# A change to a kernel

A Trainium2 kernel in raw Bass. Each change is traced through the code before it is run; then its result is given, and at the end why.

## The inputs

From the reference program:

~~~python
kernel_name = 'mk_adaln_ffn_d2_seqx_r8_7aae25'
~~~

The reference program's inputs, by name, type and shape:

~~~text
x: float32 [32, 32, 512]
condB_codebook: float32 [32]
itok_B_0_23: int32 [32]
L0_cond_weight: float32 [512, 512]
L0_cond_scale_log: float32 [512, 4, 1]
L0_cond_lora_A: float32 [64, 512]
L0_cond_lora_B: float32 [512, 64]
L0_ffn_weight_q4: int32 [8192, 16]
L0_ffn_weight_scale: float32 [8192, 1]
L0_ffn_bias: float32 [512]
L1_cond_W: float32 [512, 512]
L1_cond_b: float32 [512]
L1_cond_lora_As: float32 [32, 512, 16]
L1_cond_lora_Bs: float32 [32, 16, 512]
L1_ffn_W_gate: float16 [1792, 512]
L1_ffn_W_up: float16 [1792, 512]
L1_ffn_W_down: float16 [512, 1792]
~~~

## The kernel

This version passes the check below. Parts that the changes do not touch are left out, as marked.

~~~python
from contextlib import ExitStack
import concourse.bass as bass
from concourse import mybir
F32 = mybir.dt.float32
F32R = mybir.dt.float32r
F16 = mybir.dt.float16
I32 = mybir.dt.int32
ALU = mybir.AluOpType
ACT = mybir.ActivationFunctionType
AX_X = mybir.AxisListType.X
P = 128
T = 1024
D = 512
KT = D // P
NH = 2
N = T // NH
CODES = 32
CG = 4
RANK0 = 64
LORA0 = 32.0 / 64.0
GRP = 32
R1 = 16
LORA1 = 32.0 / 16.0
SLOTS = 32
B = 32
TB = T // B
GB = P // R1
NG = B // GB
TG = GB * TB
M = 1792
MT = M // P
C_ID = 0
C_BM = C_ID + P
C_TRI = C_BM + TG
C_IOTA = C_TRI + CODES
C_RMOD = C_IOTA + CODES
C_N = C_RMOD + 1
def build_program(nc, a, out):
    ctx = ExitStack()
    with ctx:
        def sb(name, shape, dt, stack=ctx):
            return stack.enter_context(nc.sbuf_tensor(name, shape, dt))
        def sem(name):
            return ctx.enter_context(nc.semaphore(name))
        con = sb("con", [P, C_N], F32)
        ones = sb("ones", [CODES, P], F32)
        codes_in = sb("codes_in", [P, CODES], F32)
        half = sb("half", [P, CODES], F32)
        code = sb("code", [P, CODES], F32)
        absc = sb("absc", [P, CODES], F32)
        peak = sb("peak", [P, 1], F32)
# ... lines 52 to 59 left out
        bound_c = sb("bound_c", [CODES, 1], F32)
        place = sb("place", [CODES, 2 * CODES], F32)
        jump = sb("jump", [P, 2 * CODES], F32)
        njump = sb("njump", [P, 1], I32)
        slog = sb("slog", [P, KT * CG], F32)
        scale = sb("scale", [P, KT * CG], F32)
        rscale = sb("rscale", [P, KT * CG], F32)
        bias0 = sb("bias0", [P, KT], F32)
        bias1 = sb("bias1", [P, KT], F32)
        slot = sb("slot", [P, NG], I32)
# ... lines 70 to 73 left out
        wu_raw = sb("wu_raw", [P, KT, M], F16)
        w1_hi = sb("w1_hi", [P, KT, D], F32R)
        w1_lo = sb("w1_lo", [P, KT, D], F32R)
        ad_hi = sb("ad_hi", [P, KT, D], F32R)
        ad_lo = sb("ad_lo", [P, KT, D], F32R)
        bd_hi = sb("bd_hi", [P, NG, D], F32R)
        bd_lo = sb("bd_lo", [P, NG, D], F32R)
        def zone(name, size, *uses):
            got = []
            for use in uses:
                with ExitStack() as part:
                    got.append([sb(n, s, d, part) for n, s, d in use])
            sb(name, [P, size], F32)
            return got
        (w0, q, w2t, w01), (wc_hi, wc_lo, wd_raw), (gu_w, d_w) = zone(
            "zone_l0", 4 * KT * D,
            [("w0", [P, KT, D], F32), ("q", [P, KT, D], F32), ("w2t", [P, KT, D], F32), ("w01", [P, KT, D], F32)],
            [("wc_hi", [P, KT, D], F32R), ("wc_lo", [P, KT, D], F32R), ("wd_raw", [P, MT, D], F16)],
            [("gu_w", [P, 2, 2, KT, P], F32R), ("d_w", [P, 2, D], F32R)])
        (_, q4, s2, lev, lora_a, lora_b), (x_hi, x_lo), (c_hi, c_lo) = zone(
            "zone_x", 2 * KT * T,
            [("beside_x_hi", [P, KT, T], F32), ("q4", [P, 2, D], I32), ("s2", [P, 2, D], F32),
             ("lev", [P, 2, D], I32), ("lora_a", [RANK0, D], F32), ("lora_b", [RANK0, D], F32)],
            [("x_hi", [P, KT, T], F32R), ("x_lo", [P, KT, T], F32R)],
            [("c_hi", [P, KT, T], F32R), ("c_lo", [P, KT, T], F32R)])
        ((w1_raw, ad_raw, bd_raw, ad_t), (x1_hi, x1_lo), (h, h_hi, h_lo, gact)) = zone(
# ... lines 100 to 102 left out
            [("x1_hi", [P, KT, T], F32R), ("x1_lo", [P, KT, T], F32R)],
            [("h", [P, 2, N], F32), ("h_hi", [P, 2, N], F32R), ("h_lo", [P, 2, N], F32R),
             ("gact", [P, 2, N], F32)])
        hit = sb("hit", [P, D], F32)
        ad_m = sb("ad_m", [P, 2 * TG], F32)
        ad_mhi = sb("ad_mhi", [P, 2 * TG], F32R)
        ad_mlo = sb("ad_mlo", [P, 2 * TG], F32R)
        bank = [ctx.enter_context(nc.psum_tensor(f"bank{i}", [P, N], F32)) for i in range(8)]
        delta, wc = bank[0:4], bank[4:8]
        codes_in_ready, con_in, slog_in, lora_in, q4_in, s2_in = (sem(n) for n in (
            "codes_in_ready", "con_in", "slog_in", "lora_in", "q4_in", "s2_in"))
        w0_in = [sem(f"w0_in{i}") for i in range(KT)]
        x_in = [sem(f"x_in{i}") for i in range(KT)]
        w1_in, slot_in, bias_in, gate_up_in, down_in = (sem(n) for n in (
            "w1_in", "slot_in", "bias_in", "gate_up_in", "down_in"))
        ad_in = [sem(f"ad_in{i}") for i in range(NG)]
        bd_in = [sem(f"bd_in{i}") for i in range(NG)]
        stored = sem("stored")
        names = ("tiny", "ones_set", "scale_made", "lora_scaled", "delta_made", "place_made", "jump_made",
                 "levels", "levels_used", "pool_step", "w2t_made", "quant", "w01_made", "row_made", "adt_psum",
                 "adt_made", "x_hi_made", "x_lo_made", "w1_hi_made", "w1_lo_made", "bd_hi_made", "bd_lo_made",
                 "ad_hi_made", "ad_lo_made", "wc_done", "wc_hi_made", "wc_lo_made", "x1_done", "x1_made",
                 "x1_hi_made", "x1_lo_made", "low_done", "ad_m_made", "ad_mhi_made", "ad_mlo_made", "c_done",
                 "c_hi_made", "c_lo_made", "gu_w_made", "d_w_made", "gate_done", "up_done", "gact_made",
                 "h_made", "h_hi_made", "h_lo_made", "down_done", "out_made", "jump_read", "summed")
        s = {n: sem(n) for n in names}
        block = ctx.enter_context(nc.Block())
        @block.sync
        def _(sp):
            sp.dma_start(codes_in[:, :], a["codebook"].to_broadcast([P, CODES])).then_inc(codes_in_ready, 16)
            sp.dma_start(slog[:, :], a["slog"]).then_inc(slog_in, 16)
            sp.dma_start(lora_b[:, :], a["lora_b"]).then_inc(lora_in, 16)
            sp.dma_start(lora_a[:, :], a["lora_a"]).then_inc(lora_in, 16)
            sp.dma_start(con[:, :], a["con"]).then_inc(con_in, 16)
            for t in range(KT):
                sp.dma_start(w0[:, t, :], a["w0"][t]).then_inc(w0_in[t], 16)
                if t == 0:
                    sp.dma_start(slot[:, :], a["slot"]).then_inc(slot_in, 16)
                    sp.dma_start(q4[:, :, :], a["q4"].rearrange("(w p) n -> p w n", p=P)).then_inc(q4_in, 16)
                    for w in range(2):
                        src = a["s2"][w * 8:(w + 1) * 8, :].unsqueeze(1).to_broadcast([8, 16, D])
                        sp.dma_start(s2[:, w, :], src).then_inc(s2_in, 16)
            for k in range(KT):
                sp.dma_start(x[:, k, :], a["x"][k * P:(k + 1) * P, :]).then_inc(x_in[k], 16)
            sp.dma_start(w1_raw[:, :, :], a["w1"].rearrange("(k p) n -> p k n", p=P)).then_inc(w1_in, 16)
            sp.dma_start(bias0[:, :], a["bias0"]).then_inc(bias_in, 16)
            sp.dma_start(bias1[:, :], a["bias1"]).then_inc(bias_in, 16)
            sp.dma_start(wg_raw[:, :, :], a["wg"].rearrange("(k p) m -> p k m", p=P)).then_inc(gate_up_in, 16)
            sp.dma_start(wu_raw[:, :, :], a["wu"].rearrange("(k p) m -> p k m", p=P)).then_inc(gate_up_in, 16)
            sp.wait_ge(s["wc_done"], KT)
            sp.dma_start(wd_raw[:, :, :], a["wd"].rearrange("(t p) n -> p t n", p=P)).then_inc(down_in, 16)
            for i in range(NH * KT):
                n, m = i // KT, i % KT
                sp.wait_ge(s["out_made"], i + 1)
                sp.dma_start(out[m * P:(m + 1) * P, n * N:(n + 1) * N], x[:, m, n * N:(n + 1) * N]).then_inc(stored, 16)
            sp.wait_ge(stored, 16 * NH * KT)
        @block.gpsimd
        def _(pool):
            pool.wait_ge(lora_in, 32)
            pool.tensor_scalar(lora_b[:, :], lora_b[:, :], LORA0, None, ALU.mult).then_inc(s["lora_scaled"], 1)
            for g in range(NG):
                pool.wait_ge(s["row_made"], 1)
                pool.indirect_dma_start(ad_raw[:, g, :], None, a["lora1_a"],
                                        bass.IndirectOffsetOnAxis(ap=row[:, g:g + 1], axis=0)).then_inc(ad_in[g], 16)
            done = 0
            pool.wait_ge(s2_in, 32)
            pool.tensor_scalar(s2[:, :, :], s2[:, :, :], 1.0 / 15.0, None, ALU.mult).then_inc(s["pool_step"], 1)
            done += 1
            for t in range(KT):
                pool.wait_ge(s["levels"], t + 1)
                pool.tensor_scalar(w2t[:, t, :], lev[:, t % 2, :], 2.0, -15.0, ALU.mult, ALU.add
                                   ).then_inc(s["levels_used"], 1)
                pool.wait_ge(s["levels_used"], t + 1)
                pool.wait_ge(s["pool_step"], 1)
                pool.tensor_tensor(w2t[:, t, :], w2t[:, t, :], s2[:, t // 2, :], ALU.mult).then_inc(s["w2t_made"], 1)
            for g in range(NG):
                pool.indirect_dma_start(bd_raw[:, g, :], None, a["lora1_b"],
                                        bass.IndirectOffsetOnAxis(ap=row[:, g:g + 1], axis=0)).then_inc(bd_in[g], 16)
            pool.wait_ge(s["w2t_made"], KT)
            pool.wait_ge(s["delta_made"], KT)
            for k in range(KT):
                pool.wait_ge(s["x_hi_made"], k + 1)
                pool.tensor_tensor(x_lo[:, k, :], x[:, k, :], x_hi[:, k, :].bitcast(F32), ALU.subtract
                                   ).then_inc(s["x_lo_made"], 1)
            for k in range(KT):
                pool.wait_ge(s["ad_hi_made"], k + 1)
                pool.tensor_tensor(ad_lo[:, k, :], ad_t[:, k, :], ad_hi[:, k, :].bitcast(F32), ALU.subtract
                                   ).then_inc(s["ad_lo_made"], 1)
            for k in range(KT):
                pool.wait_ge(s["w1_hi_made"], k + 1)
                pool.tensor_tensor(w1_lo[:, k, :], w1_raw[:, k, :], w1_hi[:, k, :].bitcast(F32), ALU.subtract
                                   ).then_inc(s["w1_lo_made"], 1)
            for g in range(NG):
                pool.wait_ge(s["bd_hi_made"], g + 1)
                pool.tensor_tensor(bd_lo[:, g, :], bd_raw[:, g, :], bd_hi[:, g, :].bitcast(F32), ALU.subtract
                                   ).then_inc(s["bd_lo_made"], 1)
        @block.scalar
        def _(act):
            act.wait_ge(slog_in, 16)
            act.activation(scale[:, :], slog[:, :], ACT.Exp).then_inc(s["scale_made"], 1)
            for k in range(KT):
                act.wait_ge(x_in[k], 16)
                act.activation(x_hi[:, k, :], x[:, k, :], ACT.Copy).then_inc(s["x_hi_made"], 1)
            for k in range(KT):
                act.wait_ge(s["adt_psum"], k + 1)
                act.activation(ad_t[:, k, :], wc[k][:, :], ACT.Copy).then_inc(s["adt_made"], 1)
                act.wait_ge(s["adt_made"], k + 1)
                act.activation(ad_hi[:, k, :], ad_t[:, k, :], ACT.Copy).then_inc(s["ad_hi_made"], 1)
            act.wait_ge(w1_in, 16)
            for k in range(KT):
                act.activation(w1_hi[:, k, :], w1_raw[:, k, :], ACT.Copy).then_inc(s["w1_hi_made"], 1)
            for g in range(NG):
                act.wait_ge(bd_in[g], 16)
                act.activation(bd_hi[:, g, :], bd_raw[:, g, :], ACT.Copy).then_inc(s["bd_hi_made"], 1)
            for k in range(KT):
                act.wait_ge(s["wc_done"], k + 1)
                if k == 0:
                    act.wait_ge(s["quant"], KT)
                act.activation(wc_hi[:, k, :], wc[k][:, :], ACT.Copy).then_inc(s["wc_hi_made"], 1)
            act.wait_ge(s["w1_lo_made"], KT)
            act.wait_ge(s["ad_lo_made"], KT)
            act.wait_ge(s["bd_lo_made"], NG)
            def x1_high(i):
                n, m = i // KT, i % KT
                act.wait_ge(s["x1_made"], i + 1)
                act.activation(x1_hi[:, m, n * N:(n + 1) * N], x[:, m, n * N:(n + 1) * N], ACT.Copy
                               ).then_inc(s["x1_hi_made"], 1)
            def low_high(n):
                act.wait_ge(s["ad_m_made"], n + 1)
                if n:
                    act.wait_ge(s["c_done"], KT)
                act.activation(ad_mhi[:, :], ad_m[:, :], ACT.Copy).then_inc(s["ad_mhi_made"], 1)
            def c_high(i):
                n, m = i // KT, i % KT
                act.wait_ge(s["c_done"], i + 1)
                act.activation(c_hi[:, m, n * N:(n + 1) * N], bank[KT * n + m][:, :], ACT.Identity,
                               bias=bias1[:, m:m + 1]).then_inc(s["c_hi_made"], 1)
# ... lines 240 to 246 left out
            act.wait_ge(gate_up_in, 32)
            def gate_weights(u, col, first=False):
                if not first:
                    act.wait_ge(s["gate_done"], u - 1)
                act.activation(gu_w[:, slot_of(u), 0, :, :], wg_raw[:, :, bass.ds(col, P)], ACT.Copy
                               ).then_inc(s["gu_w_made"], 1)
            def up_weights(u, col, first=False):
                if not first:
                    act.wait_ge(s["up_done"], u - 1)
                act.activation(gu_w[:, slot_of(u), 1, :, :], wu_raw[:, :, bass.ds(col, P)], ACT.Copy
                               ).then_inc(s["gu_w_made"], 1)
            def slot_of(u):
                return par[0]
# ... lines 260 to 266 left out
            def hidden(u, col2, parity, more=True):
# ... lines 268 to 275 left out
                if not (isinstance(u, int) and u < 2):
                    act.wait_ge(s["down_done"], u - 1)
                act.activation(h_hi[:, parity, :], h[:, parity, :], ACT.Copy).then_inc(s["h_hi_made"], 1)
                if more:
                    up_weights(u + 2, col2)
# ... lines 281 to 291 left out
        def _(dve):
            steps = [0]
            def link(ins):
                steps[0] += 1
                ins.then_inc(s["tiny"], 1)
                dve.wait_ge(s["tiny"], steps[0])
            dve.memset(ones[:, :], 1.0).then_inc(s["ones_set"], 1)
            dve.memset(bound[:, 0:1], -2.0)
            dve.memset(bound[:, CODES:CODES + 1], 2.0)
# ... lines 301 to 307 left out
            link(dve.reciprocal(rpeak[:, :], peak[:, :]))
            dve.tensor_scalar(code[:, :], codes_in[:, :], rpeak[:, 0:1], None, ALU.mult)
            link(dve.tensor_scalar(half[:, :], codes_in[:, :], rpeak[:, 0:1], 0.5, ALU.mult, ALU.mult))
            dve.tensor_tensor(step[:, 0:CODES - 1], code[:, 1:CODES], code[:, 0:CODES - 1], ALU.subtract)
            link(dve.tensor_tensor(bound[:, 1:CODES], half[:, 0:CODES - 1], half[:, 1:CODES], ALU.add))
            d = CODES // 4
            while d:
# ... lines 315 to 317 left out
                d //= 2
            link(dve.tensor_tensor(fresh[:, 0:CODES - 1], bound[:, 1:CODES], bound[:, 0:CODES - 1], ALU.is_gt))
            link(dve.tensor_reduce(peak[:, :], fresh[:, :], AX_X, ALU.add))
            dve.tensor_scalar(njump[:, :], peak[:, :], -1.0, 1.0, ALU.add, ALU.max)
            link(dve.tensor_tensor(fbound[:, :], bound[:, 1:CODES + 1], fresh[:, :], ALU.mult))
            dve.wait_ge(con_in, 16)
            for i, (col, src, mask) in enumerate(((rank, fresh, C_TRI), (step_c, step, C_ID), (bound_c, fbound, C_ID))):
                ins = dve.scalar_tensor_tensor(out=pick[:, i, :], in0=src[0:CODES, :], scalar=1.0,
# ... lines 326 to 330 left out
            dve.tensor_scalar(place[:, CODES:2 * CODES], iota, rank[:, 0:1], step_c[:, 0:1], ALU.is_equal,
                              ALU.mult).then_inc(s["place_made"], 1)
            dve.wait_ge(slot_in, 16)
            link(dve.tensor_scalar(row_f[:, :], slot[:, :], float(R1), con[:, C_RMOD:C_RMOD + 1], ALU.mult, ALU.add))
            dve.tensor_copy(row[:, :], row_f[:, :]).then_inc(s["row_made"], 1)
            dve.wait_ge(s["scale_made"], 1)
            link(dve.reciprocal(rscale[:, :], scale[:, :]))
            dve.wait_ge(s["jump_made"], 1)
            dve.tensor_copy(jump[:, :], bank[7][:, 0:2 * CODES]).then_inc(s["jump_read"], 1)
            dve.wait_ge(s["jump_read"], 1)
            dve.wait_ge(q4_in, 16)
            def levels(t):
                if t >= 2:
                    dve.wait_ge(s["levels_used"], t - 1)
                w, high = t // 2, t % 2
                if high:
                    dve.tensor_scalar(lev[:, t % 2, :], q4[:, w, :], 4, 15, ALU.logical_shift_right,
                                      ALU.bitwise_and).then_inc(s["levels"], 1)
                else:
                    dve.tensor_scalar(lev[:, t % 2, :], q4[:, w, :], 15, None, ALU.bitwise_and
                                      ).then_inc(s["levels"], 1)
            levels(0)
            levels(1)
            more = dve.value_load(njump[0:1, 0:1], min_val=1, max_val=CODES - 2)
            for t in range(KT):
                dve.wait_ge(w0_in[t], 16)
                dve.wait_ge(s["delta_made"], t + 1)
                link(dve.tensor_tensor(q[:, t, :], w0[:, t, :], delta[t][:, :], ALU.add))
                rs = rscale[:, t * CG:(t + 1) * CG].unsqueeze(2).to_broadcast([P, CG, P])
                sc = scale[:, t * CG:(t + 1) * CG].unsqueeze(2).to_broadcast([P, CG, P])
                q3 = q[:, t, :].rearrange("p (g n) -> p g n", g=CG)
                w3 = w01[:, t, :].rearrange("p (g n) -> p g n", g=CG)
                link(dve.tensor_tensor(q3, q3, rs, ALU.mult))
                link(dve.tensor_scalar(w01[:, t, :], q[:, t, :], jump[:, 0:1], jump[:, CODES:CODES + 1],
                                       ALU.is_gt, ALU.mult))
                with dve.Fori(0, more) as j:
                    before = more * (2 * t) + 2 * j
                    dve.tensor_scalar(hit[:, :], q[:, t, :], jump[:, bass.ds(j + 1, 1)],
                                      jump[:, bass.ds(j + CODES + 1, 1)],
                                      ALU.is_gt, ALU.mult).then_inc(s["summed"], 1)
                    dve.wait_ge(s["summed"], before + 1)
                    dve.tensor_tensor(w01[:, t, :], w01[:, t, :], hit[:, :], ALU.add).then_inc(s["summed"], 1)
                    dve.wait_ge(s["summed"], before + 2)
                link(dve.scalar_tensor_tensor(out=w3, in0=w3, scalar=code[:, 0:1], in1=sc, op0=ALU.add, op1=ALU.mult))
                dve.tensor_tensor(w01[:, t, :], w01[:, t, :], delta[t][:, :], ALU.add).then_inc(s["quant"], 1)
                if t + 2 < KT:
                    levels(t + 2)
            for k in range(KT):
                dve.wait_ge(s["wc_hi_made"], k + 1)
                if k == 0:
                    dve.wait_ge(s["quant"], KT)
                dve.tensor_tensor(wc_lo[:, k, :], wc[k][:, :], wc_hi[:, k, :].bitcast(F32), ALU.subtract
                                  ).then_inc(s["wc_lo_made"], 1)
            def x1_sum(i):
                n, m = i // KT, i % KT
                at = x[:, m, n * N:(n + 1) * N]
                dve.wait_ge(s["x1_done"], i + 1)
                dve.scalar_tensor_tensor(out=at, in0=bank[KT * n + m][:, :], scalar=bias0[:, m:m + 1], in1=at,
                                         op0=ALU.add, op1=ALU.add).then_inc(s["x1_made"], 1)
            def x1_low(i):
                n, m = i // KT, i % KT
                dve.wait_ge(s["x1_hi_made"], i + 1)
                dve.tensor_tensor(x1_lo[:, m, n * N:(n + 1) * N], x[:, m, n * N:(n + 1) * N],
                                  x1_hi[:, m, n * N:(n + 1) * N].bitcast(F32), ALU.subtract).then_inc(s["x1_lo_made"], 1)
            def low_mask(n):
                dve.wait_ge(s["low_done"], n + 1)
                if n:
                    dve.wait_ge(s["ad_mlo_made"], 1)
                mask = con[:, C_BM:C_BM + TG].unsqueeze(1).to_broadcast([P, 2, TG])
                dve.tensor_tensor(ad_m[:, :].rearrange("p (g t) -> p g t", g=2),
                                  bank[KT * n + 3][:, :].rearrange("p (g t) -> p g t", g=2), mask, ALU.mult
                                  ).then_inc(s["ad_m_made"], 1)
                dve.wait_ge(s["ad_mhi_made"], n + 1)
                dve.tensor_tensor(ad_mlo[:, :], ad_m[:, :], ad_mhi[:, :].bitcast(F32), ALU.subtract
                                  ).then_inc(s["ad_mlo_made"], 1)
            def c_low(i):
                n, m = i // KT, i % KT
                dve.wait_ge(s["c_hi_made"], i + 1)
                dve.scalar_tensor_tensor(out=c_lo[:, m, n * N:(n + 1) * N], in0=bank[KT * n + m][:, :],
                                         scalar=bias1[:, m:m + 1], in1=c_hi[:, m, n * N:(n + 1) * N].bitcast(F32),
                                         op0=ALU.add, op1=ALU.subtract).then_inc(s["c_lo_made"], 1)
            dve.wait_ge(bias_in, 32)
            for n in range(NH):
# ... lines 414 to 422 left out
            def down_weights(u, parity, t):
                if not (isinstance(u, int) and u < 2):
                    dve.wait_ge(s["down_done"], u - 1)
                dve.tensor_copy(d_w[:, parity, :].unsqueeze(1), wd_raw[:, bass.ds(t, 1), :]).then_inc(s["d_w_made"], 1)
            for m in range(KT, 2 * KT):
                c_low(m)
            dve.wait_ge(down_in, 16)
            dve.wait_ge(s["c_done"], 2 * KT)
            def hidden(u, t, parity):
                dve.wait_ge(s["gact_made"], u + 1)
                dve.wait_ge(s["up_done"], u + 1)
                if not (isinstance(u, int) and u < 2):
                    dve.wait_ge(s["h_lo_made"], u - 1)
                dve.tensor_tensor(h[:, parity, :], gact[:, parity, :], bank[2 * parity + 1][:, :], ALU.mult
                                  ).then_inc(s["h_made"], 1)
                down_weights(u, parity, t)
                dve.wait_ge(s["h_hi_made"], u + 1)
                dve.tensor_tensor(h_lo[:, parity, :], h[:, parity, :], h_hi[:, parity, :].bitcast(F32), ALU.subtract
                                  ).then_inc(s["h_lo_made"], 1)
            def out_sum(n):
                for m in range(KT):
                    at = x[:, m, n * N:(n + 1) * N]
                    dve.wait_ge(s["down_done"], (n + 1) * MT)
                    dve.tensor_tensor(at, bank[KT + m][:, :], at, ALU.add).then_inc(s["out_made"], 1)
            for n in range(NH):
                base = n * MT
# ... lines 449 to 455 left out
            out_sum(NH - 1)
        @block.tensor
        def _(pe):
            pe.wait_ge(s["ones_set"], 1)
            pe.wait_ge(s["place_made"], 1)
            pe.matmul(bank[7][:, 0:2 * CODES], ones[:, :], place[:, :], start=True, stop=True).then_inc(s["jump_made"], 1)
            pe.wait_ge(s["lora_scaled"], 1)
            for t in range(KT):
                pe.matmul(delta[t][:, :], lora_b[:, t * P:(t + 1) * P], lora_a[:, :], start=True, stop=True
                          ).then_inc(s["delta_made"], 1)
            pe.wait_ge(con_in, 16)
            pe.wait_ge(s["jump_read"], 1)
            for g in range(NG):
                pe.wait_ge(ad_in[g], 16)
            for k in range(KT):
                for g in range(NG):
                    mm = pe.transpose(wc[k][:, g * P:(g + 1) * P], ad_raw[:, g, k * P:(k + 1) * P],
                                      con[:, C_ID:C_ID + P])
                mm.then_inc(s["adt_psum"], 1)
            for t in range(KT):
                pe.wait_ge(s["quant"], t + 1)
                pe.wait_ge(s["w2t_made"], t + 1)
                for k in range(KT):
                    if t == 0:
                        pe.wait_ge(s["adt_made"], k + 1)
                    mm = pe.matmul(wc[k][:, :], w01[:, t, k * P:(k + 1) * P], w2t[:, t, :], start=(t == 0),
                                   stop=(t == KT - 1))
                    if t == KT - 1:
                        mm.then_inc(s["wc_done"], 1)
            def three(dst, w_hi, w_lo, v_hi, v_lo, start, stop):
                pe.matmul(dst, w_hi, v_hi, start=start, stop=False)
                pe.matmul(dst, w_hi, v_lo, start=False, stop=False)
                return pe.matmul(dst, w_lo, v_hi, start=False, stop=stop)
            pe.wait_ge(s["x_lo_made"], KT)
            for k in range(KT):
                pe.wait_ge(s["wc_hi_made"], k + 1)
                pe.wait_ge(s["wc_lo_made"], k + 1)
                for m in range(KT):
                    mm = three(bank[m][:, :], wc_hi[:, k, m * P:(m + 1) * P], wc_lo[:, k, m * P:(m + 1) * P],
                               x_hi[:, k, 0:N], x_lo[:, k, 0:N], k == 0, k == KT - 1)
                    if k == KT - 1:
                        mm.then_inc(s["x1_done"], 1)
            for m in range(KT):
                for k in range(KT):
                    mm = three(bank[KT + m][:, :], wc_hi[:, k, m * P:(m + 1) * P], wc_lo[:, k, m * P:(m + 1) * P],
                               x_hi[:, k, N:T], x_lo[:, k, N:T], k == 0, k == KT - 1)
                mm.then_inc(s["x1_done"], 1)
            for n in range(NH):
                pe.wait_ge(s["x1_lo_made"], (n + 1) * KT)
# ... lines 505 to 537 left out
            def down(u, parity, first=False, last=False):
                pe.wait_ge(s["d_w_made"], u + 1)
                pe.wait_ge(s["h_hi_made"], u + 1)
                pe.wait_ge(s["h_lo_made"], u + 1)
                for m in range(KT):
                    w = d_w[:, parity, m * P:(m + 1) * P]
                    pe.matmul(bank[KT + m][:, :], w, h_hi[:, parity, :], start=first, stop=False,
                              skip_group_check=True)
                    mm = pe.matmul(bank[KT + m][:, :], w, h_lo[:, parity, :], start=False, stop=last,
                                   skip_group_check=True)
                mm.then_inc(s["down_done"], 1)
# ... lines 549 to 565 left out
def host_constants(np):
    con = np.zeros((P, C_N), np.float32)
    con[:, C_ID:C_ID + P] = np.eye(P)
    rows, toks = np.arange(P)[:, None], np.arange(TG)[None, :]
    con[:, C_BM:C_BM + TG] = np.where(rows // R1 == toks // TB, LORA1, 0.0)
    con[:CODES, C_TRI:C_TRI + CODES] = np.tril(np.ones((CODES, CODES)))
    con[:, C_IOTA:C_IOTA + CODES] = np.arange(1, CODES + 1)
    con[:, C_RMOD] = np.arange(P) % R1
    return con
def kernel(**inputs):
# ... lines 576 to 602 left out
    aps = {k: nc.dram_tensor("in_" + k, x.shape, mb.dt.from_np(x.dtype), kind="ExternalInput").ap()
           for k, x in arrays.items()}
    out = nc.dram_tensor("out_t", (D, T), mb.dt.float32, kind="ExternalOutput").ap()
# ... lines 606 to 609 left out
~~~

## The check

Each version is built for the chip and then run in the instruction-level simulator with its race detector on. The run must end, and the outputs must be finite and agree with the reference within bounds. A version can fail by a data race, a semaphore race, a deadlock, NaN or inf, wrong values, a read of memory that it has not written, or a refusal by the build. The simulator fills memory that was never written with NaN and refuses most reads of bytes that still belong to an earlier tile.

## Change 1, to the kernel above

~~~diff
--- before.py
+++ after.py
@@ -60,7 +60,11 @@
         bound_c = sb("bound_c", [CODES, 1], F32)
         place = sb("place", [CODES, 2 * CODES], F32)
         jump = sb("jump", [P, 2 * CODES], F32)
+        jump_hi = sb("jump_hi", [P, CODES], F32R)
+        jump_lo = sb("jump_lo", [P, CODES], F32)
         njump = sb("njump", [P, 1], I32)
+        npairs = sb("npairs", [P, 1], I32)
+        diag = sb("diag", [P, 2, 2, P], F32R)
         slog = sb("slog", [P, KT * CG], F32)
         scale = sb("scale", [P, KT * CG], F32)
         rscale = sb("rscale", [P, KT * CG], F32)
@@ -74,8 +78,6 @@
         wu_raw = sb("wu_raw", [P, KT, M], F16)
         w1_hi = sb("w1_hi", [P, KT, D], F32R)
         w1_lo = sb("w1_lo", [P, KT, D], F32R)
-        ad_hi = sb("ad_hi", [P, KT, D], F32R)
-        ad_lo = sb("ad_lo", [P, KT, D], F32R)
         bd_hi = sb("bd_hi", [P, NG, D], F32R)
         bd_lo = sb("bd_lo", [P, NG, D], F32R)
         def zone(name, size, *uses):
@@ -85,15 +87,20 @@
                     got.append([sb(n, s, d, part) for n, s, d in use])
             sb(name, [P, size], F32)
             return got
-        (w0, q, w2t, w01), (wc_hi, wc_lo, wd_raw), (gu_w, d_w) = zone(
+        (above,), (ad_hi, ad_lo) = zone(
+            "zone_above", 2 * KT * D,
+            [("above", [P, 2, KT, D], F32R)],
+            [("ad_hi", [P, KT, D], F32R), ("ad_lo", [P, KT, D], F32R)])
+        (w0, q, w2t, dsb), (w01,), (wc_hi, wc_lo, wd_raw), (gu_w, d_w) = zone(
             "zone_l0", 4 * KT * D,
-            [("w0", [P, KT, D], F32), ("q", [P, KT, D], F32), ("w2t", [P, KT, D], F32), ("w01", [P, KT, D], F32)],
+            [("w0", [P, KT, D], F32), ("q", [P, KT, D], F32), ("w2t", [P, KT, D], F32), ("dsb", [P, KT, D], F32)],
+            [("w01", [P, KT, D], F32)],
             [("wc_hi", [P, KT, D], F32R), ("wc_lo", [P, KT, D], F32R), ("wd_raw", [P, MT, D], F16)],
             [("gu_w", [P, 2, 2, KT, P], F32R), ("d_w", [P, 2, D], F32R)])
         (_, q4, s2, lev, lora_a, lora_b), (x_hi, x_lo), (c_hi, c_lo) = zone(
             "zone_x", 2 * KT * T,
             [("beside_x_hi", [P, KT, T], F32), ("q4", [P, 2, D], I32), ("s2", [P, 2, D], F32),
-             ("lev", [P, 2, D], I32), ("lora_a", [RANK0, D], F32), ("lora_b", [RANK0, D], F32)],
+             ("lev", [P, KT, D], I32), ("lora_a", [RANK0, D], F32), ("lora_b", [RANK0, D], F32)],
             [("x_hi", [P, KT, T], F32R), ("x_lo", [P, KT, T], F32R)],
             [("c_hi", [P, KT, T], F32R), ("c_lo", [P, KT, T], F32R)])
         ((w1_raw, ad_raw, bd_raw, ad_t), (x1_hi, x1_lo), (h, h_hi, h_lo, gact)) = zone(
@@ -103,12 +110,11 @@
             [("x1_hi", [P, KT, T], F32R), ("x1_lo", [P, KT, T], F32R)],
             [("h", [P, 2, N], F32), ("h_hi", [P, 2, N], F32R), ("h_lo", [P, 2, N], F32R),
              ("gact", [P, 2, N], F32)])
-        hit = sb("hit", [P, D], F32)
         ad_m = sb("ad_m", [P, 2 * TG], F32)
         ad_mhi = sb("ad_mhi", [P, 2 * TG], F32R)
         ad_mlo = sb("ad_mlo", [P, 2 * TG], F32R)
         bank = [ctx.enter_context(nc.psum_tensor(f"bank{i}", [P, N], F32)) for i in range(8)]
-        delta, wc = bank[0:4], bank[4:8]
+        acc, delta, wc = bank[0:4], bank[4:8], bank[4:8]
         codes_in_ready, con_in, slog_in, lora_in, q4_in, s2_in = (sem(n) for n in (
             "codes_in_ready", "con_in", "slog_in", "lora_in", "q4_in", "s2_in"))
         w0_in = [sem(f"w0_in{i}") for i in range(KT)]
@@ -118,30 +124,27 @@
         ad_in = [sem(f"ad_in{i}") for i in range(NG)]
         bd_in = [sem(f"bd_in{i}") for i in range(NG)]
         stored = sem("stored")
-        names = ("tiny", "ones_set", "scale_made", "lora_scaled", "delta_made", "place_made", "jump_made",
-                 "levels", "levels_used", "pool_step", "w2t_made", "quant", "w01_made", "row_made", "adt_psum",
+        names = ("tiny", "ones_set", "scale_made", "rscale_made", "delta_made", "dsb_made", "q_sum", "q_made", "above_made", "diag_made", "acc_used", "place_made", "jump_made",
+                 "levels", "levels_used", "w2t_made", "quant", "w01_made", "row_made", "adt_psum",
                  "adt_made", "x_hi_made", "x_lo_made", "w1_hi_made", "w1_lo_made", "bd_hi_made", "bd_lo_made",
                  "ad_hi_made", "ad_lo_made", "wc_done", "wc_hi_made", "wc_lo_made", "x1_done", "x1_made",
                  "x1_hi_made", "x1_lo_made", "low_done", "ad_m_made", "ad_mhi_made", "ad_mlo_made", "c_done",
                  "c_hi_made", "c_lo_made", "gu_w_made", "d_w_made", "gate_done", "up_done", "gact_made",
-                 "h_made", "h_hi_made", "h_lo_made", "down_done", "out_made", "jump_read", "summed")
+                 "h_made", "h_hi_made", "h_lo_made", "down_done", "out_made", "jump_read", "split_made", "pairs_made")
         s = {n: sem(n) for n in names}
         block = ctx.enter_context(nc.Block())
         @block.sync
         def _(sp):
             sp.dma_start(codes_in[:, :], a["codebook"].to_broadcast([P, CODES])).then_inc(codes_in_ready, 16)
-            sp.dma_start(slog[:, :], a["slog"]).then_inc(slog_in, 16)
             sp.dma_start(lora_b[:, :], a["lora_b"]).then_inc(lora_in, 16)
-            sp.dma_start(lora_a[:, :], a["lora_a"]).then_inc(lora_in, 16)
-            sp.dma_start(con[:, :], a["con"]).then_inc(con_in, 16)
-            for t in range(KT):
-                sp.dma_start(w0[:, t, :], a["w0"][t]).then_inc(w0_in[t], 16)
-                if t == 0:
-                    sp.dma_start(slot[:, :], a["slot"]).then_inc(slot_in, 16)
-                    sp.dma_start(q4[:, :, :], a["q4"].rearrange("(w p) n -> p w n", p=P)).then_inc(q4_in, 16)
-                    for w in range(2):
-                        src = a["s2"][w * 8:(w + 1) * 8, :].unsqueeze(1).to_broadcast([8, 16, D])
-                        sp.dma_start(s2[:, w, :], src).then_inc(s2_in, 16)
+            sp.dma_start(w0[:, 0, :], a["w0"][0]).then_inc(w0_in[0], 16)
+            sp.dma_start(w0[:, 1, :], a["w0"][1]).then_inc(w0_in[1], 16)
+            sp.dma_start(q4[:, :, :], a["q4"].rearrange("(w p) n -> p w n", p=P)).then_inc(q4_in, 16)
+            sp.dma_start(w0[:, 2, :], a["w0"][2]).then_inc(w0_in[2], 16)
+            sp.dma_start(w0[:, 3, :], a["w0"][3]).then_inc(w0_in[3], 16)
+            for w in range(2):
+                src = a["s2"][w * 8:(w + 1) * 8, :].unsqueeze(1).to_broadcast([8, 16, D])
+                sp.dma_start(s2[:, w, :], src).then_inc(s2_in, 16)
             for k in range(KT):
                 sp.dma_start(x[:, k, :], a["x"][k * P:(k + 1) * P, :]).then_inc(x_in[k], 16)
             sp.dma_start(w1_raw[:, :, :], a["w1"].rearrange("(k p) n -> p k n", p=P)).then_inc(w1_in, 16)
@@ -158,22 +161,25 @@
             sp.wait_ge(stored, 16 * NH * KT)
         @block.gpsimd
         def _(pool):
-            pool.wait_ge(lora_in, 32)
-            pool.tensor_scalar(lora_b[:, :], lora_b[:, :], LORA0, None, ALU.mult).then_inc(s["lora_scaled"], 1)
+            for t in range(2):
+                pool.wait_ge(w0_in[t], 16)
+                pool.wait_ge(s["dsb_made"], t + 1)
+                pool.tensor_tensor(q[:, t, :], w0[:, t, :], dsb[:, t, :], ALU.add).then_inc(s["q_sum"], 1)
+                pool.wait_ge(s["q_sum"], t + 1)
+                pool.wait_ge(s["rscale_made"], 1)
+                q3 = q[:, t, :].rearrange("p (g n) -> p g n", g=CG)
+                rs = rscale[:, t * CG:(t + 1) * CG].unsqueeze(2).to_broadcast([P, CG, P])
+                pool.tensor_tensor(q3, q3, rs, ALU.mult).then_inc(s["q_made"], 1)
             for g in range(NG):
                 pool.wait_ge(s["row_made"], 1)
                 pool.indirect_dma_start(ad_raw[:, g, :], None, a["lora1_a"],
                                         bass.IndirectOffsetOnAxis(ap=row[:, g:g + 1], axis=0)).then_inc(ad_in[g], 16)
-            done = 0
             pool.wait_ge(s2_in, 32)
-            pool.tensor_scalar(s2[:, :, :], s2[:, :, :], 1.0 / 15.0, None, ALU.mult).then_inc(s["pool_step"], 1)
-            done += 1
             for t in range(KT):
                 pool.wait_ge(s["levels"], t + 1)
-                pool.tensor_scalar(w2t[:, t, :], lev[:, t % 2, :], 2.0, -15.0, ALU.mult, ALU.add
+                pool.tensor_scalar(w2t[:, t, :], lev[:, t, :], 2.0, -15.0, ALU.mult, ALU.add
                                    ).then_inc(s["levels_used"], 1)
                 pool.wait_ge(s["levels_used"], t + 1)
-                pool.wait_ge(s["pool_step"], 1)
                 pool.tensor_tensor(w2t[:, t, :], w2t[:, t, :], s2[:, t // 2, :], ALU.mult).then_inc(s["w2t_made"], 1)
             for g in range(NG):
                 pool.indirect_dma_start(bd_raw[:, g, :], None, a["lora1_b"],
@@ -198,16 +204,40 @@
                                    ).then_inc(s["bd_lo_made"], 1)
         @block.scalar
         def _(act):
+            act.dma_start(slog[:, :], a["slog"]).then_inc(slog_in, 16)
+            act.dma_start(lora_a[:, :], a["lora_a"]).then_inc(lora_in, 16)
+            act.dma_start(con[:, :], a["con"]).then_inc(con_in, 16)
+            act.dma_start(slot[:, :], a["slot"]).then_inc(slot_in, 16)
             act.wait_ge(slog_in, 16)
             act.activation(scale[:, :], slog[:, :], ACT.Exp).then_inc(s["scale_made"], 1)
+            for t in range(KT):
+                act.wait_ge(s["delta_made"], t + 1)
+                act.activation(dsb[:, t, :], delta[t][:, :], ACT.Copy, scale=LORA0).then_inc(s["dsb_made"], 1)
+            def diagonal(e, col, parity):
+                if not (isinstance(e, int) and e < 2):
+                    act.wait_ge(s["acc_used"], e - 1)
+                for i, part in enumerate((jump, jump_lo)):
+                    at = col + CODES if i == 0 else col
+                    act.activation(diag[:, parity, i, :], con[:, C_ID:C_ID + P], ACT.Copy,
+                                   scale=part[:, bass.ds(at, 1)]).then_inc(s["diag_made"], 1)
+            act.wait_ge(con_in, 16)
+            act.wait_ge(s["split_made"], 1)
+            act.wait_ge(s["pairs_made"], 1)
+            pairs = act.value_load(npairs[0:1, 0:1], min_val=1, max_val=CODES // 2 - 1)
+            diagonal(0, 0, 0)
+            diagonal(1, 1, 1)
+            with act.Fori(0, pairs) as j:
+                diagonal(2 * j + 2, 2 * j + 2, 0)
+                diagonal(2 * j + 3, 2 * j + 3, 1)
+            for k in range(KT):
+                act.wait_ge(s["adt_psum"], k + 1)
+                act.activation(ad_t[:, k, :], wc[k][:, :], ACT.Copy).then_inc(s["adt_made"], 1)
+            for k in range(KT):
+                act.wait_ge(s["adt_made"], k + 1)
+                act.activation(ad_hi[:, k, :], ad_t[:, k, :], ACT.Copy).then_inc(s["ad_hi_made"], 1)
             for k in range(KT):
                 act.wait_ge(x_in[k], 16)
                 act.activation(x_hi[:, k, :], x[:, k, :], ACT.Copy).then_inc(s["x_hi_made"], 1)
-            for k in range(KT):
-                act.wait_ge(s["adt_psum"], k + 1)
-                act.activation(ad_t[:, k, :], wc[k][:, :], ACT.Copy).then_inc(s["adt_made"], 1)
-                act.wait_ge(s["adt_made"], k + 1)
-                act.activation(ad_hi[:, k, :], ad_t[:, k, :], ACT.Copy).then_inc(s["ad_hi_made"], 1)
             act.wait_ge(w1_in, 16)
             for k in range(KT):
                 act.activation(w1_hi[:, k, :], w1_raw[:, k, :], ACT.Copy).then_inc(s["w1_hi_made"], 1)
@@ -218,7 +248,7 @@
                 act.wait_ge(s["wc_done"], k + 1)
                 if k == 0:
                     act.wait_ge(s["quant"], KT)
-                act.activation(wc_hi[:, k, :], wc[k][:, :], ACT.Copy).then_inc(s["wc_hi_made"], 1)
+                act.activation(wc_hi[:, k, :], wc[k][:, :], ACT.Copy, scale=1.0 / 15.0).then_inc(s["wc_hi_made"], 1)
             act.wait_ge(s["w1_lo_made"], KT)
             act.wait_ge(s["ad_lo_made"], KT)
             act.wait_ge(s["bd_lo_made"], NG)
@@ -308,6 +338,8 @@
             link(dve.reciprocal(rpeak[:, :], peak[:, :]))
             dve.tensor_scalar(code[:, :], codes_in[:, :], rpeak[:, 0:1], None, ALU.mult)
             link(dve.tensor_scalar(half[:, :], codes_in[:, :], rpeak[:, 0:1], 0.5, ALU.mult, ALU.mult))
+            dve.wait_ge(s["scale_made"], 1)
+            dve.reciprocal(rscale[:, :], scale[:, :]).then_inc(s["rscale_made"], 1)
             dve.tensor_tensor(step[:, 0:CODES - 1], code[:, 1:CODES], code[:, 0:CODES - 1], ALU.subtract)
             link(dve.tensor_tensor(bound[:, 1:CODES], half[:, 0:CODES - 1], half[:, 1:CODES], ALU.add))
             d = CODES // 4
@@ -318,7 +350,7 @@
                 d //= 2
             link(dve.tensor_tensor(fresh[:, 0:CODES - 1], bound[:, 1:CODES], bound[:, 0:CODES - 1], ALU.is_gt))
             link(dve.tensor_reduce(peak[:, :], fresh[:, :], AX_X, ALU.add))
-            dve.tensor_scalar(njump[:, :], peak[:, :], -1.0, 1.0, ALU.add, ALU.max)
+            dve.tensor_scalar(njump[:, :], peak[:, :], -1.0, 2.0, ALU.add, ALU.max)
             link(dve.tensor_tensor(fbound[:, :], bound[:, 1:CODES + 1], fresh[:, :], ALU.mult))
             dve.wait_ge(con_in, 16)
             for i, (col, src, mask) in enumerate(((rank, fresh, C_TRI), (step_c, step, C_ID), (bound_c, fbound, C_ID))):
@@ -333,54 +365,59 @@
             dve.wait_ge(slot_in, 16)
             link(dve.tensor_scalar(row_f[:, :], slot[:, :], float(R1), con[:, C_RMOD:C_RMOD + 1], ALU.mult, ALU.add))
             dve.tensor_copy(row[:, :], row_f[:, :]).then_inc(s["row_made"], 1)
-            dve.wait_ge(s["scale_made"], 1)
-            link(dve.reciprocal(rscale[:, :], scale[:, :]))
+            dve.tensor_scalar(npairs[:, :], njump[:, :], 1, None, ALU.logical_shift_right).then_inc(s["pairs_made"], 1)
             dve.wait_ge(s["jump_made"], 1)
-            dve.tensor_copy(jump[:, :], bank[7][:, 0:2 * CODES]).then_inc(s["jump_read"], 1)
+            dve.tensor_copy(jump[:, :], bank[3][:, 0:2 * CODES]).then_inc(s["jump_read"], 1)
             dve.wait_ge(s["jump_read"], 1)
+            link(dve.tensor_copy(jump_hi[:, :], jump[:, CODES:2 * CODES]))
+            dve.tensor_tensor(jump_lo[:, :], jump[:, CODES:2 * CODES], jump_hi[:, :].bitcast(F32), ALU.subtract
+                              ).then_inc(s["split_made"], 1)
             dve.wait_ge(q4_in, 16)
-            def levels(t):
-                if t >= 2:
-                    dve.wait_ge(s["levels_used"], t - 1)
+            for t in range(KT):
                 w, high = t // 2, t % 2
                 if high:
-                    dve.tensor_scalar(lev[:, t % 2, :], q4[:, w, :], 4, 15, ALU.logical_shift_right,
+                    dve.tensor_scalar(lev[:, t, :], q4[:, w, :], 4, 15, ALU.logical_shift_right,
                                       ALU.bitwise_and).then_inc(s["levels"], 1)
                 else:
-                    dve.tensor_scalar(lev[:, t % 2, :], q4[:, w, :], 15, None, ALU.bitwise_and
+                    dve.tensor_scalar(lev[:, t, :], q4[:, w, :], 15, None, ALU.bitwise_and
                                       ).then_inc(s["levels"], 1)
-            levels(0)
-            levels(1)
-            more = dve.value_load(njump[0:1, 0:1], min_val=1, max_val=CODES - 2)
+            for t in range(2, KT):
+                dve.wait_ge(w0_in[t], 16)
+                dve.wait_ge(s["dsb_made"], t + 1)
+                ins = dve.tensor_tensor(q[:, t, :], w0[:, t, :], dsb[:, t, :], ALU.add)
+            link(ins)
+            for t in range(2, KT):
+                rs = rscale[:, t * CG:(t + 1) * CG].unsqueeze(2).to_broadcast([P, CG, P])
+                q3 = q[:, t, :].rearrange("p (g n) -> p g n", g=CG)
+                ins = dve.tensor_tensor(q3, q3, rs, ALU.mult)
+            link(ins)
+            def compare(e, col, parity):
+                if not (isinstance(e, int) and e < 2):
+                    dve.wait_ge(s["acc_used"], e - 1)
+                dve.tensor_scalar(above[:, parity, :, :], q[:, :, :], jump[:, bass.ds(col, 1)], None, ALU.is_gt
+                                  ).then_inc(s["above_made"], 1)
+            pairs = dve.value_load(npairs[0:1, 0:1], min_val=1, max_val=CODES // 2 - 1)
+            dve.wait_ge(s["q_made"], 2)
+            compare(0, 0, 0)
+            compare(1, 1, 1)
+            with dve.Fori(0, pairs) as j:
+                compare(2 * j + 2, 2 * j + 2, 0)
+                compare(2 * j + 3, 2 * j + 3, 1)
             for t in range(KT):
-                dve.wait_ge(w0_in[t], 16)
-                dve.wait_ge(s["delta_made"], t + 1)
-                link(dve.tensor_tensor(q[:, t, :], w0[:, t, :], delta[t][:, :], ALU.add))
-                rs = rscale[:, t * CG:(t + 1) * CG].unsqueeze(2).to_broadcast([P, CG, P])
+                if t == 0:
+                    dve.wait_ge(s["acc_used"], 2 * pairs + 2)
                 sc = scale[:, t * CG:(t + 1) * CG].unsqueeze(2).to_broadcast([P, CG, P])
-                q3 = q[:, t, :].rearrange("p (g n) -> p g n", g=CG)
-                w3 = w01[:, t, :].rearrange("p (g n) -> p g n", g=CG)
-                link(dve.tensor_tensor(q3, q3, rs, ALU.mult))
-                link(dve.tensor_scalar(w01[:, t, :], q[:, t, :], jump[:, 0:1], jump[:, CODES:CODES + 1],
-                                       ALU.is_gt, ALU.mult))
-                with dve.Fori(0, more) as j:
-                    before = more * (2 * t) + 2 * j
-                    dve.tensor_scalar(hit[:, :], q[:, t, :], jump[:, bass.ds(j + 1, 1)],
-                                      jump[:, bass.ds(j + CODES + 1, 1)],
-                                      ALU.is_gt, ALU.mult).then_inc(s["summed"], 1)
-                    dve.wait_ge(s["summed"], before + 1)
-                    dve.tensor_tensor(w01[:, t, :], w01[:, t, :], hit[:, :], ALU.add).then_inc(s["summed"], 1)
-                    dve.wait_ge(s["summed"], before + 2)
-                link(dve.scalar_tensor_tensor(out=w3, in0=w3, scalar=code[:, 0:1], in1=sc, op0=ALU.add, op1=ALU.mult))
-                dve.tensor_tensor(w01[:, t, :], w01[:, t, :], delta[t][:, :], ALU.add).then_inc(s["quant"], 1)
-                if t + 2 < KT:
-                    levels(t + 2)
+                link(dve.scalar_tensor_tensor(out=w01[:, t, :].rearrange("p (g n) -> p g n", g=CG),
+                                              in0=acc[t][:, :].rearrange("p (g n) -> p g n", g=CG),
+                                              scalar=code[:, 0:1], in1=sc, op0=ALU.add, op1=ALU.mult))
+                dve.tensor_tensor(w01[:, t, :], w01[:, t, :], dsb[:, t, :], ALU.add).then_inc(s["quant"], 1)
             for k in range(KT):
                 dve.wait_ge(s["wc_hi_made"], k + 1)
                 if k == 0:
                     dve.wait_ge(s["quant"], KT)
-                dve.tensor_tensor(wc_lo[:, k, :], wc[k][:, :], wc_hi[:, k, :].bitcast(F32), ALU.subtract
-                                  ).then_inc(s["wc_lo_made"], 1)
+                dve.scalar_tensor_tensor(out=wc_lo[:, k, :], in0=wc[k][:, :], scalar=1.0 / 15.0,
+                                         in1=wc_hi[:, k, :].bitcast(F32), op0=ALU.mult, op1=ALU.subtract
+                                         ).then_inc(s["wc_lo_made"], 1)
             def x1_sum(i):
                 n, m = i // KT, i % KT
                 at = x[:, m, n * N:(n + 1) * N]
@@ -456,15 +493,31 @@
             out_sum(NH - 1)
         @block.tensor
         def _(pe):
-            pe.wait_ge(s["ones_set"], 1)
-            pe.wait_ge(s["place_made"], 1)
-            pe.matmul(bank[7][:, 0:2 * CODES], ones[:, :], place[:, :], start=True, stop=True).then_inc(s["jump_made"], 1)
-            pe.wait_ge(s["lora_scaled"], 1)
+            pe.wait_ge(lora_in, 32)
             for t in range(KT):
                 pe.matmul(delta[t][:, :], lora_b[:, t * P:(t + 1) * P], lora_a[:, :], start=True, stop=True
                           ).then_inc(s["delta_made"], 1)
+            pe.wait_ge(s["ones_set"], 1)
+            pe.wait_ge(s["place_made"], 1)
+            pe.matmul(bank[3][:, 0:2 * CODES], ones[:, :], place[:, :], start=True, stop=True).then_inc(s["jump_made"], 1)
+            def add_jump(e, parity, first=False):
+                pe.wait_ge(s["above_made"], e + 1)
+                pe.wait_ge(s["diag_made"], 2 * e + 2)
+                for half_ in range(2):
+                    for t in range(KT):
+                        mm = pe.matmul(acc[t][:, :], diag[:, parity, half_, :], above[:, parity, t, :],
+                                       start=first and half_ == 0, stop=False, skip_group_check=True)
+                mm.then_inc(s["acc_used"], 1)
+            pe.wait_ge(s["jump_read"], 1)
+            pe.wait_ge(s["pairs_made"], 1)
+            pairs = pe.value_load(npairs[0:1, 0:1], min_val=1, max_val=CODES // 2 - 1)
+            add_jump(0, 0, first=True)
+            add_jump(1, 1)
+            with pe.Fori(0, pairs) as j:
+                add_jump(2 * j + 2, 0)
+                add_jump(2 * j + 3, 1)
             pe.wait_ge(con_in, 16)
-            pe.wait_ge(s["jump_read"], 1)
+            pe.wait_ge(s["dsb_made"], KT)
             for g in range(NG):
                 pe.wait_ge(ad_in[g], 16)
             for k in range(KT):
~~~

### Trace

**Step 1. The diff in order.**
- Buffers: `jump_hi`, `jump_lo`, `npairs` and `diag` [P,2,2,P] are added, and `hit` is removed.
- `ad_hi`/`ad_lo` move into a new `zone_above` shared with `above`.
- `zone_l0`: `dsb` takes the place of `w01`, and `w01` becomes a use of its own at the zone's base.
- `zone_x`: `lev` grows from [P,2,D] to [P,KT,D].
- PSUM: `acc` = banks 0-3, `delta` and `wc` = banks 4-7.
- Semaphores: `lora_scaled`, `pool_step` and `summed` go. `rscale_made`, `dsb_made`, `q_sum`, `q_made`, `above_made`, `diag_made`, `acc_used`, `split_made` and `pairs_made` come.
- Queues: `slog`, `lora_a`, `con` and `slot` loads move to the scalar queue, and the sync loads are reordered.
- GpSimd: forms `q` for t=0,1, and no longer scales `lora_b` or `s2`.
- Scalar: `dsb`, the diagonals, and the 1/15 factor in `wc_hi`.
- Vector: `rscale` earlier, `npairs`, the split of `jump`, `compare`, `w01` from `acc`, and 1/15 in `wc_lo`.
- Tensor: `delta` first, the jump broadcast into bank 3, and `add_jump`.

**Step 2. `zone_above` and `zone_l0`.** `above` is 2·4·512·4 = 16384 bytes, and `ad_hi` plus `ad_lo` are 8192 + 8192, so the zone holds both uses. `ad_hi` is written after `act.wait_ge(s["adt_made"], k + 1)`, which follows transposes issued behind every `add_jump`; matmuls complete in program order, so `above` has been read.
In `zone_l0`, `w01` lies on `w0`. The reads of `w0[:, 0:2]` end before `q_made` 2, and those for t=2,3 before `link(ins)`. The write follows `acc_used` at `2 * pairs + 2`. `wc_hi[:, k]` lies on `w01[:, k]`, last read in round t=k, before the `wc_done` count k+1. `wd_raw` covers 14336 bytes over `w2t` and part of `dsb`, and waits for `wc_done` KT, which stands behind `quant` KT. These overlays are ordered.

**Step 3. `zone_x` in bytes.** The zone is reserved by `sb(name, [P, size], F32)` with size `2 * KT * T` = 8192 elements, 32768 bytes per partition. The first use before the change: `beside_x_hi` 16384, `q4` 4096, `s2` 4096, `lev` 4096, `lora_a` 2048, `lora_b` 2048, a total of 32768, which is exact. After the change `lev` is 8192, so the total is 36864. Offsets: `q4` 16384, `s2` 20480, `lev` 24576 to 32768, `lora_a` 32768 to 34816, `lora_b` 34816 to 36864. Both LoRA tiles lie wholly past the reservation.

Does anything keep those 4096 bytes for them? `with ExitStack() as part:` frees the use's tensors before the zone's own tensor is taken, and that tensor covers only 32768 bytes. The next allocations are the next zone's, from the same point. Its first use unpacks as `(w1_raw, ad_raw, bd_raw, ad_t)`. The shape lines are left out, but the unpacking has no spacer in front, so `w1_raw` is at the base. Indexed [P, KT, D], it occupies at least 4096 bytes even at two bytes per element. `lora_a` and `lora_b` therefore alias the start of `w1_raw`.

**Step 4. Is that alias ordered?** Writers: `sp.dma_start(lora_b[:, :], ...)` on sync, `act.dma_start(lora_a[:, :], ...)` on scalar, and `sp.dma_start(w1_raw[:, :, :], ...)` on sync. Readers of the LoRA tiles: `pe.matmul(delta[t][:, :], lora_b[...], lora_a[:, :], ...)` after `pe.wait_ge(lora_in, 32)`.

The sync queue's program is `codes_in`, `lora_b`, two `w0`, `q4`, two `w0`, two `s2`, four `x`, then `w1_raw`. Its first printed wait is `sp.wait_ge(s["wc_done"], KT)`, after `w1_raw` and the gate/up loads. So the `w1_raw` write waits for neither `lora_in` nor `delta_made`. The Trainium skill's DMA page says that two DMAs are not ordered even on one engine and queue, and that only a wait on the completion semaphore orders them. Nothing thus orders the `w1_raw` write against either LoRA load, nor against the four matmuls that read 64 partitions of these bytes. It is likely later in time because twelve transfers precede it, but that is timing. The access is an unordered write/write and write/read pair.

**Step 5. Other members of `zone_x`.** `x_lo` takes offsets 16384 to 32768, exactly `q4`, `s2` and `lev`. GpSimd writes it after `w2t_made` KT, which covers the last reads of `lev` and `s2`; `levels` covers `q4`. That part closes, and the fault is confined to the two LoRA tiles.

**Step 6. Banks.** Could the jump matmul in bank 3 meet an accumulation? The vector copy reads bank 3 and raises `jump_read`; the tensor queue waits on it before `add_jump(0, 0, first=True)`. Start is set for e=0, half 0 on each of the four banks, and later writes accumulate. `delta` in banks 4-7 is read by scalar, and the transposes wait for `s["dsb_made"], KT`. Banks 0-3 are reused for `x1` after `quant`. Closed.

**Step 7. Loop counts.** `njump` is 2 to 30, so `pairs` is 1 to 15. Trip j=0 handles e=2,3; a middle trip j=7 handles 16,17; the last, j=14, handles 30,31. The second-half column reaches 31+32 = 63, inside `jump`'s 64. For e=2 the wait is `acc_used` ≥ 1, freeing parity 0; for e=31 it is ≥ 30, with e=29 done. `diag_made` reaches 2e+2. With `pairs`=15 the final wait is 32, which equals 2+30 increments. No cycle appears: vector and scalar each run two elements ahead of the tensor queue.

**Step 8. Operands and values.** `diag` and `above` are both F32R. The high diagonal reads `jump` and rounds on output, and `jump_lo` carries the remainder under `split_made`. The skipped `s2` scaling of 1/15 reappears in both `wc_hi` and `wc_lo`, and LORA0 in `dsb`. GpSimd reads `dsb` in SBUF, not PSUM. `npairs` is published by `pairs_made` to scalar and tensor; on vector a later `link` stands before its `value_load`. Nothing here fails.

**Step 9. Forecast.** One fault remains: growing `lev` without growing `zone_x` pushes `lora_a` and `lora_b` onto `w1_raw`, whose load has no wait. It is met at the start of the run, before any of the new arithmetic matters. Actual corruption depends on timing, but the missing order does not, so the race detector should report a data race. Wrong values would be the second choice.

Verdict before the run: it fails with a data race (chance of passing: 6 in 100).

### Result

The version failed with a data race.

~~~text
RaceCondition: Single-core race (core 0)
WRITE(w1_raw) without proper synchronization with prior op READ(lora_a) which is PE instruction #4, but this WRITE is only synchronized with PE instructions through #0. The current op is SDMA packets on HWDGE queue of SP (qSPDynamicHW) engines 0,1,2,3,4,5,6,7,8,9,10,11,12,13,14,15 (#13 on engine 0).
Prior Instruction I-870 :  PE Matmult out=[dt.float32@bank7_set:[[512, 128], [1, 512]]] in=[dt.float32@lora_a_set:[[512, 64], [1, 512]], dt.float32@lora_b_set+384:[[512, 64], [1, 128]]] start_tensor_calc=True stop_tensor_calc=True tile_size=(64, 128) tile_position=(0, 0)  update:S[delta_made]++1
Current Instruction I-65 :  SP DMACopy out=[dt.float32@w1_raw_set:[[2048, 128], [512, 4], [1, 512]]] in=[dt.float32@in_w1_set:[[512, 128], [65536, 4], [1, 512]]] queue=qSPDynamicHW mode=Copy oob_is_err=True cce_op=AluOpType.bypass single_packet=False ant_dge_precooked=True  update:S[w1_in]+=16
~~~

## Trying a fix

Steps 3 and 4 found this. `WRITE(w1_raw)` is SP's I-65; the earlier `READ(lora_a)`, PE instruction #4, is I-870, the last `delta` matmul (`lora_b_set+384`). Moving both LoRA tiles under `x_hi` ends the alias, and scalar waits for `delta_made` KT before writing `x_hi`.

~~~diff
--- before.py
+++ after.py
@@ -98,8 +98,8 @@
             [("wc_hi", [P, KT, D], F32R), ("wc_lo", [P, KT, D], F32R), ("wd_raw", [P, MT, D], F16)],
             [("gu_w", [P, 2, 2, KT, P], F32R), ("d_w", [P, 2, D], F32R)])
-        (_, q4, s2, lev, lora_a, lora_b), (x_hi, x_lo), (c_hi, c_lo) = zone(
+        (lora_a, lora_b, _, q4, s2, lev), (x_hi, x_lo), (c_hi, c_lo) = zone(
             "zone_x", 2 * KT * T,
-            [("beside_x_hi", [P, KT, T], F32), ("q4", [P, 2, D], I32), ("s2", [P, 2, D], F32),
-             ("lev", [P, KT, D], I32), ("lora_a", [RANK0, D], F32), ("lora_b", [RANK0, D], F32)],
+            [("lora_a", [RANK0, D], F32), ("lora_b", [RANK0, D], F32), ("beside_x_hi", [P, KT - 1, T], F32),
+             ("q4", [P, 2, D], I32), ("s2", [P, 2, D], F32), ("lev", [P, KT, D], I32)],
             [("x_hi", [P, KT, T], F32R), ("x_lo", [P, KT, T], F32R)],
             [("c_hi", [P, KT, T], F32R), ("c_lo", [P, KT, T], F32R)])
~~~

The first use now totals 2048 + 2048 + 12288 + 4096 + 4096 + 8192 = 32768 bytes, exactly the zone, with `q4`, `s2` and `lev` at their old offsets. The new overlay on `x_hi` is ordered: the four `dsb` copies wait for every `delta` matmul and precede `x_hi` on the scalar queue. No wait or space is added. The remaining risk is a second fault in the new loops or the left-out lines that the early race hid. Chance of passing: 82 in 100.

The patched version passed the check.

The run confirms the byte sum and that the order already printed protects the new overlay on `x_hi`. It does not show behaviour on a chip, where the patched version was not run. The patch cures the fault: it removes the overlap, adds no wait and gives up no part of the change. Another place to mend is the sync queue, with a wait for `delta_made` at KT before the `w1_raw` load.

## Why change 1 failed

The deciding rule comes from the zone code: `sb(name, [P, size], F32)` reserves only the stated size, and bytes used past it belong to the next allocation too. Before the change the first use summed to exactly 32768 bytes, so the unguarded `w1_raw` load met no LoRA tile. On a chip the overlap is real: the Trainium skill's overview says that engines run unsynchronized except through semaphores, so corruption is possible, though timing decides it.

The trace in hindsight. The forecast was right. Steps 3 and 4 decided it.

False: step 4, "twelve transfers precede it". Thirteen sync transfers do: `codes_in`, `lora_b`, two `w0`, `q4`, two `w0`, two `s2`, four `x`.

Step 3 placed `w1_raw` at the next zone's base although its shape lines are left out; the message confirms the overlap, and its pattern has 4 × 512 elements per partition. Step 7's upper limit of 30 for `njump` rests partly on left-out lines that fill `fresh`. The patched version passed, so no second fault lay behind the first in this check.

To carry over. When one tile in a hand-sized overlay zone grows, add up that use in bytes against the reserved size; any tile past the end shares bytes with the next allocation, whose writer may have no wait on the tile's readers.
